# A change to a kernel

A Trainium2 kernel in Tile for eight cores. Each change is traced through the code before it is run; then its result is given, and at the end why.

## The inputs

From the reference program:

~~~python
kernel_name = 'mk_adaln_d1_jaxref_r2_d6423a'
~~~

The reference program's inputs, by name, type and shape, before any split over the cores:

~~~text
L0_attn_x: bfloat16 [2, 4096, 512]
L0_attn_wq: bfloat16 [512, 512]
L0_attn_wk: bfloat16 [512, 512]
L0_attn_wv: bfloat16 [512, 512]
L0_attn_wo: bfloat16 [512, 512]
L0_attn_wg1: bfloat16 [512, 128]
L0_attn_wg2: bfloat16 [128, 512]
L0_attn_norm_w: bfloat16 [512]
L0_ffn_W_r: bfloat16 [512, 512]
L0_ffn_W_k: bfloat16 [512, 512]
L0_ffn_W_v: bfloat16 [512, 512]
L0_ffn_mu_r: bfloat16 [512]
L0_ffn_mu_k: bfloat16 [512]
L0_c: bfloat16 [2, 512]
L0_wmod: bfloat16 [512, 3072]
~~~

## The kernel

This version passes the check below. Lines that stand in the diff are not repeated here, as marked.

~~~python
import numpy as np
import concourse.bass as bass
from concourse import mybir
from concourse.libnrt import (
    PhysicalAddress,
    get_dma_mask_from_physical,
    physical_to_logical_core_id,
)
A = mybir.AluOpType
AF = mybir.ActivationFunctionType
BF = mybir.dt.bfloat16
F32 = mybir.dt.float32
U8 = mybir.dt.uint8
G8 = [list(range(8))]
PSUM = bass.MemoryType.PSUM
POOL = mybir.EngineType.Pool
SP = mybir.EngineType.SP
P = 128
E = 512
NP = 4
EPS = 1e-5
def input_shard_spec():
    return {
        "L0_attn_x": ("core_a", ("core_b", "hbm"), None),
        "L0_c": ("core_a", None),
    }
def _chip(arm):
    base = (int(arm) % 128) // 8 * 8
    return {physical_to_logical_core_id(base + k, arm.node_id_4) % 8: base + k for k in range(8)}
def _const_table():
    s = np.arange(128)[:, None]
    t = np.arange(32)[None, :]
    sm = s % 32
    ident = np.eye(128)
    m4 = (sm // 4 < t // 4)
# ... lines 36 to 42 stand in the diff
        b, j = divmod(pid, 4)
        for i in range(3):
            if i < j:
                tab[pid, 4 * b + i] = 1.0
            else:
                tab[pid, 8 + i] = 1.0
        if j > 0:
            tab[pid, 16 + pid - 1] = 1.0
    return np.tile(tab.reshape(1, 8 * 24), (128, 1))
def kernel(tc, ins, outs):
    nc = tc.nc
    out = outs[0]
    V, S, G, T = nc.vector, nc.scalar, nc.gpsimd, nc.tensor
    from contextlib import ExitStack
    with ExitStack() as es:
        cst = es.enter_context(tc.tile_pool(name="cst", bufs=1))
# ... lines 59 to 102 stand in the diff
            nc.sync.dma_start_transpose(out=t[:], in_=ins[nme][:, :])
# ... lines 104 to 173 stand in the diff
        for h in range(4):
            f = f2[:, h % 2, :]
# ... lines 176 to 184 stand in the diff
            off = 0
            n = 512
            while n >= 8:
                sv = src.rearrange("p (n two l) -> p n two l", two=2, l=2)
                dst = D[:, off : off + n] if n > 8 else D128[:, h, :]
                G.tensor_tensor(out=dst.rearrange("p (n l) -> p n l", l=2), in0=sv[:, :, 0, :], in1=sv[:, :, 1, :], op=A.mult)
# ... lines 191 to 226 stand in the diff
                    o, n = doffs[b]
                    d = Dbf[:, h, o : o + n]
                dv = d.rearrange("p (n two l) -> p n two l", two=2, l=2)
                nb = 256 // b
                q = QB[:, h, :].rearrange("p (n two i l) -> p n two i l", two=2, i=b, l=2)
                k = KB[:, h, :].rearrange("p (n two i l) -> p n two i l", two=2, i=b, l=2)
                dl = dv[:, :, 0, :].unsqueeze(2).to_broadcast([P, nb, b, 2])
# ... lines 234 to 312 stand in the diff
                    cp, cl = c % 4, c // 4
                    for i in (0, 2):
# ... lines 315 to 357 stand in the diff
            inc = cc.remote_dma_broadcast_einops(
# ... lines 359 to 382 stand in the diff
            V.tensor_scalar(out=sgn[:], in0=p[:], scalar1=0.0, scalar2=0.5, op0=A.is_ge, op1=A.subtract)
# ... lines 384 to 398 stand in the diff
            sf = s_[:].rearrange("p h v -> p (h v)")
            V.tensor_scalar(out=sf, in0=every[:, i].rearrange("p h v -> p (h v)"), scalar1=cm[:, i : i + 1], scalar2=None, op0=A.mult)
            V.scalar_tensor_tensor(out=sf, in0=every[:, 4 + i].rearrange("p h v -> p (h v)"), scalar=cm[:, 4 + i : 5 + i], in1=sf,
                                   op0=A.mult, op1=A.add)
            sel.append(s_)
        cur = sel[0][:, :, 0:P]
        for i in range(1, 3):
            dd = sb([P, 4], F32, tag="dd", bufs=2)
            V.tensor_scalar(out=dd[:], in0=sel[i][:, :, P], scalar1=cm[:, 8 + i : 9 + i], scalar2=None, op0=A.add)
            nxt = sb([P, 4, P], tag="sin", bufs=2)
            for h in range(4):
                V.scalar_tensor_tensor(out=nxt[:, h, :], in0=cur[:, h, :], scalar=dd[:, h : h + 1], in1=sel[i][:, h, 0:P],
# ... lines 411 to 462 stand in the diff
        with tc.collective(replica_groups=G8, shared_outs=[ev2[:]], sems=1) as cc:
# ... lines 464 to 538 stand in the diff
~~~

## The check

Each version is built for the chip and then run in the instruction-level simulator with its race detector on. The run must end, and the outputs must be finite and agree with the reference within bounds. A version can fail by a data race, a semaphore race, a deadlock, NaN or inf, wrong values, a read of memory that it has not written, or a refusal by the build. The simulator fills memory that was never written with NaN and refuses most reads of bytes that still belong to an earlier tile. Tile gives a tile its slot at its first write; tiles of one tag take their slots in the order in which the code first writes them, while other ready work may be reordered; a deadlock over slots is found when the kernel is built. The race detector takes semaphore waits and drains, with what follows from them, as order. Queue order serves between TensorE's matmuls and transposes, except in the row-tile case below; on another engine it does not order a compute instruction's write after an earlier compute instruction's read, whatever the distance. It also counts as data races, when nothing orders them, two engines on one PSUM bank and 32-partition quadrant, reads included; two matmuls from different row tiles of one tiling mode into one bank and quadrant; and two Pool instructions in which different Q7 cores both read or both write the same 16 partitions, the cores being counted from each operand's start partition. A wait on an engine's compute instruction covers its earlier compute instructions. Most reads of SBUF or PSUM bytes last written under another tensor's name are refused, padding included.

## Change 1, to the kernel above

~~~diff
--- before.py
+++ after.py
@@ -36,7 +36,9 @@
     m2 = (sm // 4 == t // 4) & (sm // 2 < t // 2)
     m1 = (sm // 2 == t // 2) & (sm < t)
     m0 = sm == t
-    return np.concatenate([ident, m4, m2, m1, m0], axis=1).astype(np.float32)
+    m8 = (sm // 8 < t // 8)
+    m4 = (sm // 8 == t // 8) & m4
+    return np.concatenate([ident, m4, m2, m1, m0, m8], axis=1).astype(np.float32)
 def _core_table():
     tab = np.zeros((8, 24), np.float32)
     for pid in range(8):
@@ -59,44 +61,47 @@
         wk_ = es.enter_context(tc.tile_pool(name="wk", bufs=1))
         mm = es.enter_context(tc.tile_pool(name="mm", bufs=1, space=PSUM))
         dr = es.enter_context(tc.tile_pool(name="dr", bufs=1, space=bass.MemoryType.DRAM))
-        def ps(shape, dt=F32, tag="mm", bufs=4):
-            return mm.tile(shape, dt, tag=tag, bufs=bufs, name=tag)
+        PB = {"mm": 3, "lv": 3, "tp": 2}
+        def ps(shape, dt=F32, tag="mm"):
+            return mm.tile(shape, dt, tag=tag, bufs=PB[tag], name=tag)
         def sb(shape, dt=BF, tag=None, bufs=1):
             return wk_.tile(shape, dt, tag=tag, bufs=bufs, name=tag)
+        def cols(ap, i):
+            return ap.rearrange("p k (cp t cl) -> p k cp t cl", cp=4, cl=2)[:, :, i // 2, :, i % 2]
+        x = sb([P, 8, E], tag="x")
+        xv = ins["L0_attn_x"][0, :, :].rearrange("(cl cp p) e -> cp p cl e", cl=2, cp=4)
+        for cp in range(4):
+            (nc.sync if cp % 2 == 0 else nc.scalar).dma_start(out=x[:, 2 * cp : 2 * cp + 2, :], in_=xv[cp])
         cT = cst.tile([P, 4], BF, name="cT")
-        nc.scalar.dma_start(out=cT[:], in_=ins["L0_c"][:, :].rearrange("o (k p) -> p (o k)", p=P))
+        nc.gpsimd.dma_start(out=cT[:], in_=ins["L0_c"][:, :].rearrange("o (k p) -> p (o k)", p=P))
         tab = nc.inline_tensor(_const_table(), name="ctab")
-        ctf = cst.tile([P, 256], F32, name="ctf")
+        ctf = cst.tile([P, 288], F32, name="ctf")
         nc.gpsimd.dma_start(out=ctf[:], in_=tab[:, :])
-        x = sb([P, 8, E], tag="x")
-        xv = ins["L0_attn_x"][0, :, :].rearrange("(cl cp th tl) e -> cp th tl cl e", cl=2, cp=4, th=2)
-        for i in range(8):
-            nc.sync.dma_start(out=x[:, i, :], in_=xv[i // 2, i % 2])
         wmv = ins["L0_wmod"][:, :].rearrange("(k p) n -> p k n", p=P)
         def load_w(name, shape_k, n, eng):
             t = cst.tile([P, shape_k, n], BF, name=name + "_s")
             eng.dma_start(out=t[:], in_=ins[name][:, :].rearrange("(k p) n -> p k n", p=P))
             return t
         def load_mod(m, eng):
-            t = sb([P, 4, E], tag="wmod", bufs=3)
-            eng.dma_start(out=t[:], in_=wmv[:, :, m * E : (m + 1) * E])
+            t = sb([P, 4, 2 * E], tag="wmod", bufs=2)
+            eng.dma_start(out=t[:], in_=wmv[:, :, m * E : (m + 2) * E])
             return t
-        mod_sa = load_mod(0, nc.scalar)
-        mod_ca = load_mod(1, nc.scalar)
+        mod01 = load_mod(0, nc.scalar)
         wkk = load_w("L0_attn_wk", 4, E, nc.sync)
         wq = load_w("L0_attn_wq", 4, E, nc.sync)
         wv = load_w("L0_attn_wv", 4, E, nc.sync)
-        wg1 = load_w("L0_attn_wg1", 4, P, nc.scalar)
-        wg2 = cst.tile([P, E], BF, name="wg2")
-        nc.scalar.dma_start(out=wg2[:], in_=ins["L0_attn_wg2"][:, :])
         vec = cst.tile([P, 3, 4], BF, name="vec")
         for j, nme in enumerate(("L0_attn_norm_w", "L0_ffn_mu_r", "L0_ffn_mu_k")):
-            nc.scalar.dma_start(out=vec[:, j, :], in_=ins[nme].rearrange("(k p) -> p k", p=P))
+            nc.gpsimd.dma_start(out=vec[:, j, :], in_=ins[nme].rearrange("(k p) -> p k", p=P))
         ctb = nc.inline_tensor(_core_table(), name="cotab")
         pid = nc.gpsimd.partition_id()
         cm = cst.tile([P, 24], F32, name="cm")
         nc.gpsimd.dma_start(out=cm[:], in_=ctb[:, bass.ds(pid * 24, 24)])
+        wg1 = load_w("L0_attn_wg1", 4, P, nc.sync)
+        wg2 = cst.tile([P, E], BF, name="wg2")
+        nc.sync.dma_start(out=wg2[:], in_=ins["L0_attn_wg2"][:, :])
         wo = load_w("L0_attn_wo", 4, E, nc.sync)
+        mod23 = load_mod(2, nc.sync)
         ffnT = {}
         for nme in ("L0_ffn_W_r", "L0_ffn_W_k", "L0_ffn_W_v"):
             t = cst.tile([P, 4, E], BF, name=nme + "_T")
@@ -104,70 +109,94 @@
             ffnT[nme] = t
         idb = cst.tile([P, P], BF, name="idb")
         V.tensor_copy(out=idb[:], in_=ctf[:, 0:128])
-        msk = cst.tile([P, 4, 8, 32], U8, name="msk")
-        for r in range(1, 4):
-            V.tensor_copy(
-                out=msk[:, r], in_=ctf[:, 128 + 32 * r : 160 + 32 * r].unsqueeze(1).to_broadcast([P, 8, 32])
-            )
-        mulm = cst.tile([P, 16, 32], F32, name="mulm")
-        V.tensor_copy(out=mulm[:], in_=ctf[:, 128:160].unsqueeze(1).to_broadcast([P, 16, 32]))
-        vecf = cst.tile([P, 3, 4], F32, name="vecf")
-        V.tensor_copy(out=vecf[:], in_=vec[:])
+        mhalf = cst.tile([P, 1], F32, name="mhalf")
+        V.memset(mhalf[:], -0.5)
+        onesE = cst.tile([P, P], BF, name="onesE")
+        G.memset(onesE[:], -1.0 / E)
+        m32 = cst.tile([P, 4, 8, 32], U8, name="m32")
+        m8 = cst.tile([P, 8, 32], U8, name="m8")
+        diagm = cst.tile([P, 8, 32], F32, name="diagm")
         sg = cst.tile([P, 4], BF, name="sg")
         S.activation(out=sg[:], in_=cT[:], func=AF.Sigmoid)
         sc = cst.tile([P, 4], BF, name="sc")
         V.tensor_tensor(out=sc[:], in0=cT[:], in1=sg[:], op=A.mult)
-        scb = cst.tile([P, 4, P], BF, name="scb")
-        V.tensor_copy(out=scb[:], in_=sc[:].unsqueeze(2).to_broadcast([P, 4, P]))
         modp = cst.tile([P, 4, 4], F32, name="modp")
-        def mod_part(slot, wt, plus1):
+        def mod_part(slot, wt, off, plus1):
             p = ps([P, 4])
             for et in range(4):
                 for k in range(4):
-                    T.matmul(p[:, et : et + 1], lhsT=wt[:, k, et * P : (et + 1) * P], rhs=sc[:, k : k + 1],
+                    T.matmul(p[:, et : et + 1], lhsT=wt[:, k, off + et * P : off + (et + 1) * P], rhs=sc[:, k : k + 1],
                              start=(k == 0), stop=(k == 3))
             V.tensor_scalar(out=modp[:, slot, :], in0=p[:], scalar1=1.0 if plus1 else 0.0, scalar2=None, op0=A.add)
-        mod_part(0, mod_sa, False)
-        mod_part(1, mod_ca, True)
-        mhalf = cst.tile([P, 1], F32, name="mhalf")
-        V.memset(mhalf[:], -0.5)
-        def ln_norm(dst, src, eps):
-            st = sb([P, 6], F32, tag="st", bufs=6)
+        def moments(s1, s2, eps):
+            m = sb([P, 1], F32, tag="mn", bufs=8)
+            G.tensor_scalar(out=m[:], in0=s1, scalar1=1.0 / E, scalar2=None, op0=A.mult)
+            t1 = sb([P, 1], F32, tag="t1", bufs=8)
+            G.tensor_scalar(out=t1[:], in0=m[:], scalar1=m[:], scalar2=eps, op0=A.mult, op1=A.subtract)
+            v = sb([P, 1], F32, tag="va", bufs=8)
+            G.tensor_scalar(out=v[:], in0=s2, scalar1=1.0 / E, scalar2=t1[:], op0=A.mult, op1=A.subtract)
+            rs = sb([P, 1], F32, tag="rs", bufs=8)
+            G.tensor_tensor(out=rs[:], in0=v[:], in1=mhalf[:], op=A.pow)
+            return m[:], rs[:]
+        def sumsq(src):
+            q = sb([P, 1], F32, tag="sq", bufs=8)
+            jk = sb([P, E], tag="jk", bufs=2)
+            S.activation(out=jk[:], in_=src, func=AF.Square, accum_out=q[:])
+            return q[:]
+        def stat_act(src, eps):
+            s1 = sb([P, 1], F32, tag="s1", bufs=8)
+            jk = sb([P, E], tag="jk", bufs=2)
+            S.activation(out=jk[:], in_=src, func=AF.Identity, accum_out=s1[:])
+            return moments(s1[:], sumsq(src), eps)
+        def stat_dve(src, eps):
+            st = sb([P, 6], F32, tag="st", bufs=4)
             V.bn_stats(out=st[:], in_=src)
-            mv = sb([P, 2], F32, tag="mv", bufs=6)
+            mv = sb([P, 2], F32, tag="mv", bufs=8)
             V.bn_aggr(out=mv[:], in_=st[:])
-            rs = sb([P, 1], F32, tag="rs", bufs=6)
-            ve = sb([P, 1], F32, tag="ve", bufs=6)
+            ve = sb([P, 1], F32, tag="va", bufs=8)
             G.tensor_scalar(out=ve[:], in0=mv[:, 1:2], scalar1=eps, scalar2=None, op0=A.add)
+            rs = sb([P, 1], F32, tag="rs", bufs=8)
             G.tensor_tensor(out=rs[:], in0=ve[:], in1=mhalf[:], op=A.pow)
-            V.tensor_scalar(out=dst, in0=src, scalar1=mv[:, 0:1], scalar2=rs[:], op0=A.subtract, op1=A.mult)
+            return mv[:, 0:1], rs[:]
+        def norm(dst, src, m, rs):
+            V.tensor_scalar(out=dst, in0=src, scalar1=m, scalar2=rs, op0=A.subtract, op1=A.mult)
         hT_ = sb([P, 4, 1026], tag="hT")
         hT = hT_[:, :, 0:1024]
+        xns = []
+        for i in range(8):
+            m, rs = (stat_act if i in (2, 3, 6) else stat_dve)(x[:, i, :], EPS)
+            xn = sb([P, E], tag="xn", bufs=6)
+            norm(xn[:], x[:, i, :], m, rs)
+            xns.append(xn)
+            if i == 0:
+                mod_part(0, mod01, 0, False)
+                mod_part(1, mod01, E, True)
         for half in range(2):
-            xns = []
-            for i in range(4 * half, 4 * half + 4):
-                xn = sb([P, E], tag="xn", bufs=5)
-                ln_norm(xn[:], x[:, i, :], EPS)
-                xns.append(xn)
             for et in range(4):
-                tp = ps([P, E], BF)
-                for q, xn in enumerate(xns):
-                    T.transpose(tp[:, q * P : (q + 1) * P], xn[:, et * P : (et + 1) * P], idb[:])
-                S.activation(out=hT[:, et, half * 512 : half * 512 + 512], in_=tp[:], func=AF.Identity,
-                             scale=modp[:, 1, et : et + 1], bias=modp[:, 0, et : et + 1])
+                tp = ps([P, 4, P], BF, tag="tp")
+                for q in range(4):
+                    T.transpose(tp[:, q, :], xns[4 * half + q][:, et * P : (et + 1) * P], idb[:])
+                dst = hT[:, et, half * 512 : half * 512 + 512].rearrange("p (cp t cl) -> p cp cl t", cp=2, cl=2)
+                srcp = tp[:].rearrange("p (cp cl) t -> p cp cl t", cp=2)
+                if et % 2 == 0:
+                    S.activation(out=dst, in_=srcp, func=AF.Identity, scale=modp[:, 1, et : et + 1], bias=modp[:, 0, et : et + 1])
+                else:
+                    V.tensor_scalar(out=dst, in0=srcp, scalar1=modp[:, 1, et : et + 1], scalar2=modp[:, 0, et : et + 1],
+                                    op0=A.mult, op1=A.add)
         KB = sb([P, 4, 1024], tag="KB")
-        QR = sb([P, 4, 1024], tag="QR")
-        QB = sb([P, 4, 1024], tag="QB")
+        QX = sb([P, 2, 4, 1024], tag="QX")
+        QR, QB = QX[:, 0], QX[:, 1]
         ab = sb([P, 4, 1024], tag="ab")
         Dbf = sb([P, 4, 1024], tag="Dbf")
         D128 = cst.tile([P, 4, 8], F32, name="D128")
-        def proj(w, m, half):
-            p = ps([P, E])
+        Af = sb([P, 4, 8, P], tag="Af")
+        G.memset(Af[:], 0.0)
+        def proj(w, m, half, tag="mm"):
+            p = ps([P, E], tag=tag)
             for k in range(4):
                 T.matmul(p[:], lhsT=w[:, k, m * P : (m + 1) * P], rhs=hT[:, k, half * 512 : half * 512 + 512],
                          start=(k == 0), stop=(k == 3))
             return p
-        D32s = []
         f2 = sb([P, 2, 1024], F32, tag="f")
         a2 = sb([P, 2, 1024], F32, tag="a")
         D2 = sb([P, 2, 1024], F32, tag="D")
@@ -176,9 +205,9 @@
             for half in range(2):
                 p = proj(wkk, h, half)
                 S.activation(out=f2[:, h % 2, half * 512 : half * 512 + 512], in_=p[:], func=AF.Sigmoid, scale=-1.0)
-            G.tensor_scalar(out=KB[:, h, :], in0=f, scalar1=-1.0, scalar2=1.0, op0=A.mult, op1=A.add)
             a = a2[:, h % 2, :]
             V.scalar_tensor_tensor(out=a, in0=f, scalar=0.5, in1=f, op0=A.is_equal, op1=A.subtract)
+            V.tensor_scalar(out=KB[:, h, :], in0=f, scalar1=-1.0, scalar2=1.0, op0=A.mult, op1=A.add)
             S.activation(out=ab[:, h, :], in_=a, func=AF.Copy)
             D = D2[:, h % 2, :]
             src = a
@@ -191,36 +220,32 @@
                 src = dst
                 off += n
                 n //= 2
-            S.activation(out=Dbf[:, h, 0:512], in_=D[:, 0:512], func=AF.Copy)
-            S.activation(out=Dbf[:, h, 512:1008], in_=D[:, 512:1008], func=AF.Copy)
+            S.activation(out=Dbf[:, h, 0:1008], in_=D[:, 0:1008], func=AF.Copy)
+        for r in range(1, 4):
+            G.tensor_copy(out=m32[:, r], in_=ctf[:, 128 + 32 * r : 160 + 32 * r].unsqueeze(1).to_broadcast([P, 8, 32]))
+        G.tensor_copy(out=m32[:, 0], in_=ctf[:, 128:160].unsqueeze(1).to_broadcast([P, 8, 32]))
+        G.tensor_copy(out=m8[:], in_=ctf[:, 256:288].unsqueeze(1).to_broadcast([P, 8, 32]))
+        G.tensor_copy(out=diagm[:], in_=ctf[:, 224:256].unsqueeze(1).to_broadcast([P, 8, 32]))
+        vecf = cst.tile([P, 3, 4], F32, name="vecf")
+        G.tensor_copy(out=vecf[:], in_=vec[:])
         for h in range(4):
             for half in range(2):
                 p = proj(wq, h, half)
                 S.activation(out=QR[:, h, half * 512 : half * 512 + 512], in_=p[:], func=AF.Silu)
-        hTv = hT.rearrange("p k (cp t cl) -> p k cp t cl", cp=4, cl=2)
-        Vt = sb([P, 8, E], tag="Vt")
-        for c in range(8):
-            p = ps([P, E])
-            for k in range(4):
-                T.matmul(p[:], lhsT=hTv[:, k, c % 4, :, c // 4], rhs=wv[:, k, :], start=(k == 0), stop=(k == 3))
-            S.activation(out=Vt[:, c, :], in_=p[:], func=AF.Copy)
-        for h in range(4):
             V.tensor_tensor(out=QB[:, h, :], in0=QR[:, h, :], in1=ab[:, h, :], op=A.mult)
         KBv = KB[:].rearrange("p h (cp t cl) -> p h cp t cl", cp=4, cl=2)
-        QBv = QB[:].rearrange("p h (cp t cl) -> p h cp t cl", cp=4, cl=2)
-        QRv = QR[:].rearrange("p h (cp t cl) -> p h cp t cl", cp=4, cl=2)
+        QXv = QX[:].rearrange("p a h (cp t cl) -> p a h cp t cl", cp=4, cl=2)
+        QBv = QXv[:, 1]
         Ad = sb([P, 4, 8, 32], tag="Ad")
-        Af = sb([P, 4, 8, P], tag="Af")
-        G.memset(Af[:], 0.0)
-        doffs = {1: None}
+        doffs = {}
         off, n, b = 0, 512, 2
         while b <= 64:
             doffs[b] = (off, n)
             off += n
             n //= 2
             b *= 2
-        def update(b):
-            for h in range(4):
+        def update(b, hp):
+            for h in (2 * hp, 2 * hp + 1):
                 if b == 1:
                     d = ab[:, h, :]
                 else:
@@ -234,79 +259,60 @@
                 drr = dv[:, :, 1, :].unsqueeze(2).to_broadcast([P, nb, b, 2])
                 V.tensor_tensor(out=q[:, :, 1], in0=q[:, :, 1], in1=dl, op=A.mult)
                 V.tensor_tensor(out=k[:, :, 0], in0=k[:, :, 0], in1=drr, op=A.mult)
-        def lvl32(Qv, hp, p, extra=False):
+        def lvl(p, hp):
             for hh in range(2):
                 h = 2 * hp + hh
                 for c in range(8):
                     cp, cl = c % 4, c // 4
                     for i in range(4):
                         T.matmul(p[32 * i : 32 * i + 32, hh, c, :], lhsT=KBv[:, h, cp, 32 * i : 32 * i + 32, cl],
-                                 rhs=Qv[:, h, cp, 32 * i : 32 * i + 32, cl], start=True, stop=True,
+                                 rhs=QBv[:, h, cp, 32 * i : 32 * i + 32, cl], start=True, stop=True,
                                  tile_position=(0, 32 * i))
-        pdiag = [ps([P, 2, 8, 32], tag="lv", bufs=4) for _ in range(2)]
+        def merge(p, hp, mask):
+            for hh in range(2):
+                V.copy_predicated(out=Ad[:, 2 * hp + hh], mask=mask, data=p[:, hh])
         for hp in range(2):
-            lvl32(QRv, hp, pdiag[hp])
-        p1 = []
+            for h in (2 * hp, 2 * hp + 1):
+                p = ps([P, 8, 2, 32], tag="lv")
+                for c in range(8):
+                    cp, cl = c % 4, c // 4
+                    for i in range(4):
+                        T.matmul(p[32 * i : 32 * i + 32, c], lhsT=KBv[:, h, cp, 32 * i : 32 * i + 32, cl],
+                                 rhs=QXv[:, :, h, cp, 32 * i : 32 * i + 32, cl], start=True, stop=True,
+                                 tile_position=(0, 32 * i))
+                V.tensor_tensor(out=Ad[:, h], in0=p[:, :, 0], in1=diagm[:], op=A.mult)
+                V.copy_predicated(out=Ad[:, h], mask=m32[:, 2], data=p[:, :, 1])
+            update(1, hp)
+        for b, r in ((2, 1), (4, 0)):
+            for hp in range(2):
+                p = ps([P, 2, 8, 32], tag="lv")
+                lvl(p, hp)
+                update(b, hp)
+                merge(p, hp, m32[:, r])
+        p8 = []
         for hp in range(2):
-            p = ps([P, 2, 8, 32], tag="lv", bufs=4)
-            lvl32(QBv, hp, p)
-            p1.append(p)
-        mf = mulm[:]
-        Adv = Ad[:].rearrange("p (hp hh) c t -> p hp (hh c) t", hp=2)
-        mdiag = msk[:, 3]
-        mk16 = cst.tile([P, 4, 16, 32], U8, name="mk16")
-        for r in range(1, 4):
-            V.tensor_copy(out=mk16[:, r, 0:8], in_=msk[:, r])
-            V.tensor_copy(out=mk16[:, r, 8:16], in_=msk[:, r])
-        diagm = cst.tile([P, 16, 32], F32, name="diagm")
-        V.tensor_copy(out=diagm[:], in_=ctf[:, 224:256].unsqueeze(1).to_broadcast([P, 16, 32]))
-        def pv(p):
-            return p[:].rearrange("p a c t -> p (a c) t")
+            p = ps([P, 2, 8, 32], tag="lv")
+            lvl(p, hp)
+            update(8, hp)
+            p8.append(p)
         for hp in range(2):
-            V.tensor_tensor(out=Adv[:, hp], in0=pv(pdiag[hp]), in1=diagm[:], op=A.mult)
+            p = p8[hp]
+            for hh in range(2):
+                h = 2 * hp + hh
+                for c in range(8):
+                    cp, cl = c % 4, c // 4
+                    for i in range(4):
+                        T.matmul(p[32 * i : 32 * i + 16, hh, c, 16:32],
+                                 lhsT=KBv[:, h, cp, 32 * i : 32 * i + 16, cl],
+                                 rhs=QBv[:, h, cp, 32 * i + 16 : 32 * i + 32, cl], start=True, stop=True,
+                                 tile_position=(0, 32 * i))
+            update(16, hp)
+            merge(p, hp, m8[:])
+            for i in range(4):
+                G.tensor_copy(out=Af[32 * i : 32 * i + 32, 2 * hp : 2 * hp + 2, :, 32 * i : 32 * i + 32],
+                              in_=Ad[32 * i : 32 * i + 32, 2 * hp : 2 * hp + 2])
         for hp in range(2):
-            V.copy_predicated(out=Adv[:, hp], mask=mk16[:, 2], data=pv(p1[hp]))
-        update(1)
-        for hp in range(2):
-            p = ps([P, 2, 8, 32], tag="lv", bufs=4)
-            lvl32(QBv, hp, p)
-            V.copy_predicated(out=Adv[:, hp], mask=mk16[:, 1], data=pv(p))
-        update(2)
-        p4 = []
-        for hp in range(2):
-            p = ps([P, 2, 8, 32], tag="lv", bufs=4)
-            lvl32(QBv, hp, p)
-            p4.append(p)
-        update(4)
-        for h in range(4):
-            p = p4[h // 2]
-            for c in range(8):
-                cp, cl = c % 4, c // 4
-                for (r0, rn, c0, cn) in ((0, 24, 24, 8), (0, 8, 8, 8)):
-                    for i in range(4):
-                        T.matmul(p[32 * i + r0 : 32 * i + r0 + rn, h % 2, c, c0 : c0 + cn],
-                                 lhsT=KBv[:, h, cp, 32 * i + r0 : 32 * i + r0 + rn, cl],
-                                 rhs=QBv[:, h, cp, 32 * i + c0 : 32 * i + c0 + cn, cl], start=True, stop=True,
-                                 tile_position=(0, 32 * i))
-        update(8)
-        for h in range(4):
-            p = p4[h // 2]
-            for c in range(8):
-                cp, cl = c % 4, c // 4
-                for i in range(4):
-                    T.matmul(p[32 * i : 32 * i + 16, h % 2, c, 16:32],
-                             lhsT=KBv[:, h, cp, 32 * i : 32 * i + 16, cl],
-                             rhs=QBv[:, h, cp, 32 * i + 16 : 32 * i + 32, cl], start=True, stop=True,
-                             tile_position=(0, 32 * i))
-        mk4 = cst.tile([P, 16, 32], U8, name="mk4")
-        V.tensor_copy(out=mk4[:], in_=ctf[:, 128:160].unsqueeze(1).to_broadcast([P, 16, 32]))
-        for hp in range(2):
-            V.copy_predicated(out=Adv[:, hp], mask=mk4[:], data=pv(p4[hp]))
-        for i in range(4):
-            V.tensor_copy(out=Af[32 * i : 32 * i + 32, :, :, 32 * i : 32 * i + 32], in_=Ad[32 * i : 32 * i + 32])
-        update(16)
-        for hp in range(2):
-            p = ps([P, 2, 8, 32], tag="lv", bufs=4)
+            p = ps([P, 2, 8, 32], tag="lv")
             for hh in range(2):
                 h = 2 * hp + hh
                 for c in range(8):
@@ -315,43 +321,53 @@
                         T.matmul(p[32 * i : 32 * i + 32, hh, c, :], lhsT=KBv[:, h, cp, 32 * i : 32 * i + 32, cl],
                                  rhs=QBv[:, h, cp, 32 * i + 32 : 32 * i + 64, cl], start=True, stop=True,
                                  tile_position=(0, 32 * i))
+            update(32, hp)
             for i in (0, 2):
                 S.activation(out=Af[32 * i : 32 * i + 32, 2 * hp : 2 * hp + 2, :, 32 * i + 32 : 32 * i + 64],
                              in_=p[32 * i : 32 * i + 32], func=AF.Copy)
-        update(32)
-        for h in range(4):
-            p = ps([64, 8, 64], tag="lv", bufs=4)
-            for c in range(8):
-                cp, cl = c % 4, c // 4
-                for i in range(2):
-                    T.matmul(p[32 * i : 32 * i + 32, c, :], lhsT=KBv[:, h, cp, 32 * i : 32 * i + 32, cl],
-                             rhs=QBv[:, h, cp, 64:128, cl], start=True, stop=True, tile_position=(0, 32 * i))
-            S.activation(out=Af[0:64, h, :, 64:128], in_=p[:], func=AF.Copy)
-        update(64)
+        for hp in range(2):
+            for h in (2 * hp, 2 * hp + 1):
+                p = ps([64, 8, 64], tag="lv")
+                for c in range(8):
+                    cp, cl = c % 4, c // 4
+                    for i in range(2):
+                        T.matmul(p[32 * i : 32 * i + 32, c, :], lhsT=KBv[:, h, cp, 32 * i : 32 * i + 32, cl],
+                                 rhs=QBv[:, h, cp, 64:128, cl], start=True, stop=True, tile_position=(0, 32 * i))
+                S.activation(out=Af[0:64, h, :, 64:128], in_=p[:], func=AF.Copy)
+            update(64, hp)
+        Vt = sb([P, 8, E], tag="Vt")
+        for c in range(8):
+            i = (c % 4) * 2 + c // 4
+            p = ps([P, E])
+            for k in range(4):
+                T.matmul(p[:], lhsT=cols(hT, i)[:, k], rhs=wv[:, k, :], start=(k == 0), stop=(k == 3))
+            S.activation(out=Vt[:, c, :], in_=p[:], func=AF.Copy)
         Sst = sb([P, 8, 4, P], tag="Sst")
         Dpre = cst.tile([P, 4, 9], F32, name="Dpre")
-        V.memset(Dpre[:, :, 0:1], 1.0)
+        G.memset(Dpre[:, :, 0:1], 1.0)
         D128v = D128[:].rearrange("p h (cp cl) -> p h cl cp", cl=2)
         for c in range(8):
-            V.tensor_tensor(out=Dpre[:, :, c + 1 : c + 2], in0=Dpre[:, :, c : c + 1],
+            G.tensor_tensor(out=Dpre[:, :, c + 1 : c + 2], in0=Dpre[:, :, c : c + 1],
                             in1=D128v[:, :, c // 4, c % 4 : c % 4 + 1], op=A.mult)
         mine = sb([P, 4, P + 2], tag="mine")
-        V.memset(Sst[:, 0], 0.0)
+        G.tensor_copy(out=mine[:, :, P : P + 2], in_=Dpre[:, :, 8:9].to_broadcast([P, 4, 2]))
         for c in range(8):
             cp, cl = c % 4, c // 4
-            tp = ps([P, 4, P], BF)
+            tp = ps([P, 4, P], BF, tag="tp")
             for h in range(4):
                 T.transpose(tp[:, h, :], KBv[:, h, cp, :, cl], idb[:])
             kt = sb([P, 4, P], tag="kt", bufs=3)
             S.activation(out=kt[:], in_=tp[:], func=AF.Copy)
-            u = ps([P, 4, P])
+            u = ps([P, 4, P], tag="lv")
             for h in range(4):
                 T.matmul(u[:, h, :], lhsT=kt[:, h, :], rhs=Vt[:, c, h * P : (h + 1) * P], start=True, stop=True)
+            if c == 0:
+                S.activation(out=Sst[:, 1], in_=u[:], func=AF.Copy)
+                continue
             for h in range(4):
                 dst = Sst[:, c + 1, h, :] if c < 7 else mine[:, h, 0:P]
                 V.scalar_tensor_tensor(out=dst, in0=Sst[:, c, h, :], scalar=D128v[:, h, cl, cp : cp + 1], in1=u[:, h, :],
                                        op0=A.mult, op1=A.add)
-        V.tensor_copy(out=mine[:, :, P : P + 2], in_=Dpre[:, :, 8:9].to_broadcast([P, 4, 2]))
         every = sb([P, 8, 4, P + 2], tag="D")
         with tc.collective(replica_groups=G8, shared_outs=[every[:]], sems=1) as cc:
             (rv,) = cc.sems
@@ -359,24 +375,22 @@
                 every[:].rearrange("p r h v -> p r (h v)"), mine[:].rearrange("p h v -> p (h v)"),
                 remote_sem=rv, repeat="R p f -> S p R f")
             cc.wait_inc(rv, inc, acquire=[every[:]])
-        g1T = cst.tile([P, 1024], BF, name="g1T")
+        g1T = cst.tile([P, 1, 1024], BF, name="g1T")
         for half in range(2):
+            p = proj(wg1, 0, half)
+            S.activation(out=g1T[:, 0, half * 512 : half * 512 + 512], in_=p[:], func=AF.Copy)
+        gate = sb([P, 8, E], tag="a")
+        for i in range(8):
+            p = ps([P, E])
+            T.matmul(p[:], lhsT=cols(g1T[:], i)[:, 0], rhs=wg2[:], start=True, stop=True)
+            S.activation(out=gate[:, i, :], in_=p[:], func=AF.Tanh, scale=0.5)
+        mod45 = load_mod(4, nc.sync)
+        scb = cst.tile([P, 4, P], BF, name="scb")
+        G.tensor_copy(out=scb[:], in_=sc[:].unsqueeze(2).to_broadcast([P, 4, P]))
+        def bcast_row(wt, off, scl):
             p = ps([P, E])
             for k in range(4):
-                T.matmul(p[:], lhsT=wg1[:, k, :], rhs=hT[:, k, half * 512 : half * 512 + 512], start=(k == 0), stop=(k == 3))
-            S.activation(out=g1T[:, half * 512 : half * 512 + 512], in_=p[:], func=AF.Copy)
-        g1v = g1T[:].rearrange("p (cp t cl) -> p cp t cl", cp=4, cl=2)
-        gate = sb([P, 8, E], tag="a")
-        for c in range(8):
-            p = ps([P, E])
-            T.matmul(p[:], lhsT=g1v[:, c % 4, :, c // 4], rhs=wg2[:], start=True, stop=True)
-            S.activation(out=gate[:, c, :], in_=p[:], func=AF.Tanh, scale=0.5)
-        wT = {}
-        m = load_mod(2, nc.scalar)
-        def bcast_row(wt, scl):
-            p = ps([P, E])
-            for k in range(4):
-                T.matmul(p[:], lhsT=scb[:, k, :], rhs=wt[:, k, :], start=(k == 0), stop=(k == 3))
+                T.matmul(p[:], lhsT=scb[:, k, :], rhs=wt[:, k, off : off + E], start=(k == 0), stop=(k == 3))
             mag = sb([P, E], F32, tag="mag")
             S.activation(out=mag[:], in_=p[:], func=AF.Abs, scale=scl)
             sgn = sb([P, E], F32, tag="sgn")
@@ -384,15 +398,30 @@
             g = sb([P, E], BF, tag="gv", bufs=2)
             V.scalar_tensor_tensor(out=g[:], in0=mag[:], scalar=0.25 * scl, in1=sgn[:], op0=A.max, op1=A.mult)
             return g
-        ga = bcast_row(m, 2.0)
+        ga = bcast_row(mod23, 0, 2.0)
         for k in range(4):
-            G.tensor_tensor(out=wo[:, k, :], in0=wo[:, k, :], in1=ga[:], op=A.mult)
-        mod_part(2, load_mod(3, nc.scalar), False)
-        mod_part(3, load_mod(4, nc.scalar), True)
-        gbh = bcast_row(load_mod(5, nc.scalar), 1.0)
+            V.scalar_tensor_tensor(out=wo[:, k, :], in0=wo[:, k, :], scalar=vecf[:, 0, k : k + 1], in1=ga[:], op0=A.mult, op1=A.mult)
+        pc = ps([P, E])
+        for k in range(4):
+            T.matmul(pc[:], lhsT=onesE[:], rhs=wo[:, k, :], start=(k == 0), stop=(k == 3))
+        wc = cst.tile([P, 4, E], BF, name="wc")
+        for k in range(4):
+            V.tensor_tensor(out=wc[:, k, :], in0=wo[:, k, :], in1=pc[:], op=A.add)
+        mod_part(2, mod23, E, False)
+        mod_part(3, mod45, 0, True)
+        gbh = bcast_row(mod45, E, 1.0)
         WvT = ffnT["L0_ffn_W_v"]
         for k in range(4):
             G.tensor_tensor(out=WvT[:, k, :], in0=WvT[:, k, :], in1=gbh[:], op=A.mult)
+        Dpb = cst.tile([P, 4, 8], BF, name="Dpb")
+        G.tensor_copy(out=Dpb[:].rearrange("p h (cp cl) -> p h cl cp", cl=2),
+                      in_=Dpre[:, :, 0:8].rearrange("p h (cl cp) -> p h cl cp", cl=2))
+        QC = sb([P, 4, 1024], tag="Dbf")
+        QCv = QC[:].rearrange("p h (cp t cl) -> p h cp t cl", cp=4, cl=2)
+        for h in range(4):
+            V.tensor_tensor(out=QCv[:, h], in0=QBv[:, h],
+                            in1=Dpb[:, h, :].rearrange("p (cp cl) -> p cp cl", cl=2).unsqueeze(2).to_broadcast([P, 4, P, 2]),
+                            op=A.mult)
         sel = []
         for i in range(3):
             s_ = sb([P, 4, P + 2], tag="sel", bufs=3)
@@ -411,52 +440,47 @@
                                        op0=A.mult, op1=A.add)
             cur = nxt[:]
         sin = cur
-        Dpb = cst.tile([P, 4, 8], BF, name="Dpb")
-        V.tensor_copy(out=Dpb[:].rearrange("p h (cp cl) -> p h cl cp", cl=2),
-                      in_=Dpre[:, :, 0:8].rearrange("p h (cl cp) -> p h cl cp", cl=2))
-        QC = sb([P, 4, 1024], tag="Dbf")
-        QCv = QC[:].rearrange("p h (cp t cl) -> p h cp t cl", cp=4, cl=2)
-        for h in range(4):
-            V.tensor_tensor(out=QCv[:, h], in0=QBv[:, h],
-                            in1=Dpb[:, h, :].rearrange("p (cp cl) -> p cp cl", cl=2).unsqueeze(2).to_broadcast([P, 4, P, 2]),
-                            op=A.mult)
         onT = sb([P, 4, 1024], tag="f")
-        onTv = onT[:].rearrange("p k (cp t cl) -> p k cp t cl", cp=4, cl=2)
-        def attn_out(c):
-            cp, cl = c % 4, c // 4
-            o = ps([P, 4, P])
+        h2 = sb([P, 4, 1026], tag="hT")
+        def attn_out(i):
+            cp, cl = i // 2, i % 2
+            c = cl * 4 + cp
+            o = ps([P, 4, P], tag="lv")
             for h in range(4):
                 T.matmul(o[:, h, :], lhsT=Af[:, h, c, :], rhs=Vt[:, c, h * P : (h + 1) * P], start=True, stop=False)
                 if c > 0:
                     T.matmul(o[:, h, :], lhsT=QBv[:, h, cp, :, cl], rhs=Sst[:, c, h, :], start=False, stop=False)
                 T.matmul(o[:, h, :], lhsT=QCv[:, h, cp, :, cl], rhs=sin[:, h, :], start=False, stop=True)
             y = sb([P, E], tag="y", bufs=3)
-            V.scalar_tensor_tensor(out=y[:], in0=gate[:, c, :], scalar=1.0, in1=o[:].rearrange("p h v -> p (h v)"), op0=A.add, op1=A.mult)
-            on = sb([P, E], tag="on", bufs=3)
-            ln_norm(on[:], y[:], EPS * 1024.0)
-            tp = ps([P, 4, P], BF)
+            s1 = sb([P, 1], F32, tag="s1", bufs=8)
+            V.scalar_tensor_tensor(out=y[:], in0=gate[:, i, :], scalar=1.0, in1=o[:].rearrange("p h v -> p (h v)"),
+                                   op0=A.add, op1=A.mult, accum_out=s1[:])
+            tp = ps([P, 4, P], BF, tag="tp")
             for et in range(4):
-                T.transpose(tp[:, et, :], on[:, et * P : (et + 1) * P], idb[:])
-            for et in range(4):
-                S.activation(out=onTv[:, et, cp, :, cl], in_=tp[:, et, :], func=AF.Copy, scale=vecf[:, 0, et : et + 1])
-        h2 = sb([P, 4, 1026], tag="hT")
-        def post(i):
+                T.transpose(tp[:, et, :], y[:, et * P : (et + 1) * P], idb[:])
+            S.activation(out=cols(onT[:], i), in_=tp[:], func=AF.Copy)
+            _, rs = moments(s1[:], sumsq(y[:]), EPS * 1024.0)
             p = ps([P, E])
             for k in range(4):
-                T.matmul(p[:], lhsT=onT[:, k, i * P : (i + 1) * P], rhs=wo[:, k, :], start=(k == 0), stop=(k == 3))
-            V.tensor_tensor(out=x[:, i, :], in0=p[:], in1=x[:, i, :], op=A.add)
-            xn = sb([P, E], tag="xn", bufs=5)
-            ln_norm(xn[:], x[:, i, :], EPS)
-            tp = ps([P, 4, P], BF)
+                T.matmul(p[:], lhsT=cols(onT[:], i)[:, k], rhs=wc[:, k, :], start=(k == 0), stop=(k == 3))
+            s2 = sb([P, 1], F32, tag="s1", bufs=8)
+            V.scalar_tensor_tensor(out=x[:, i, :], in0=p[:], scalar=rs, in1=x[:, i, :], op0=A.mult, op1=A.add, accum_out=s2[:])
+            m, rs2 = moments(s2[:], sumsq(x[:, i, :]), EPS)
+            xn = sb([P, E], tag="xn", bufs=6)
+            norm(xn[:], x[:, i, :], m, rs2)
+            return xn
+        def ln2_out(cp, xa, xb):
             for et in range(4):
-                T.transpose(tp[:, et, :], xn[:, et * P : (et + 1) * P], idb[:])
-            for et in range(4):
-                S.activation(out=h2[:, et, 2 + i * P : 2 + (i + 1) * P], in_=tp[:, et, :], func=AF.Identity,
-                             scale=modp[:, 3, et : et + 1], bias=modp[:, 2, et : et + 1])
-        attn_out(3)
-        attn_out(7)
-        post(6)
-        post(7)
+                tp = ps([P, 2, P], BF, tag="tp")
+                for q, xn in enumerate((xa, xb)):
+                    T.transpose(tp[:, q, :], xn[:, et * P : (et + 1) * P], idb[:])
+                dst = h2[:, et, 2 + cp * 256 : 2 + cp * 256 + 256].rearrange("p (t cl) -> p cl t", cl=2)
+                S.activation(out=dst, in_=tp[:], func=AF.Identity, scale=modp[:, 3, et : et + 1], bias=modp[:, 2, et : et + 1])
+        def attn_pair(cp):
+            xb = attn_out(2 * cp + 1)
+            xa = attn_out(2 * cp)
+            ln2_out(cp, xa, xb)
+        attn_pair(3)
         last = cst.tile([P, 4], BF, name="last")
         V.tensor_copy(out=last[:], in_=h2[:, :, 1025])
         ev2 = cst.tile([P, 8, 4], BF, name="ev2")
@@ -464,75 +488,89 @@
             (rv,) = cc.sems
             inc = cc.remote_dma_broadcast_einops(ev2[:], last[:], remote_sem=rv, repeat="R p f -> S p R f")
             cc.wait_inc(rv, inc, acquire=[ev2[:]])
-        for cp in range(3):
-            attn_out(cp)
-            attn_out(cp + 4)
-            post(2 * cp)
-            post(2 * cp + 1)
-        em = cst.tile([P, 8, 4], F32, name="em")
-        V.tensor_tensor(out=em[:], in0=ev2[:], in1=cm[:, 16:24].unsqueeze(2).to_broadcast([P, 8, 4]), op=A.mult)
-        prev = cst.tile([P, 4], F32, name="prev")
-        V.tensor_reduce(out=prev[:], in_=em[:].rearrange("p r k -> p k r"), op=A.add, axis=mybir.AxisListType.X)
-        V.tensor_copy(out=h2[:, :, 0], in_=prev[:])
-        V.tensor_copy(out=h2[:, :, 1], in_=h2[:, :, 1024])
         dif = sb([P, 4, 1024], tag="ab")
-        xr = sb([P, 4, 1024], tag="QR")
+        xrk = sb([P, 2, 4, 1024], tag="QX")
+        xr, ka = xrk[:, 0], xrk[:, 1]
         xk = sb([P, 4, 1024], tag="KB")
-        ka = sb([P, 4, 1024], tag="QB")
         WrT, WkT = ffnT["L0_ffn_W_r"], ffnT["L0_ffn_W_k"]
-        bigd = dr.tile([8, 4, P, 2 * E], BF, name="bigd")
-        ot = sb([P, 8, E], tag="Vt")
-        ov = out[:, :, :].rearrange("b (j cl cp th tl) e -> (b j) cp th tl cl e", j=4, cl=2, cp=4, th=2)
-        for half in range(2):
-            cs = slice(half * 512, half * 512 + 512)
+        bigd = dr.tile([4, 2, 8, P, E], BF, name="bigd")
+        ot = sb([P, 8, E], tag="Vt_o")
+        ov = out[:, :, :].rearrange("b (j cl cp p) e -> cp cl (b j) p e", j=4, cl=2, cp=4)
+        def prev_row():
+            em = cst.tile([P, 8, 4], F32, name="em")
+            V.tensor_tensor(out=em[:], in0=ev2[:], in1=cm[:, 16:24].unsqueeze(2).to_broadcast([P, 8, 4]), op=A.mult)
+            prev = cst.tile([P, 4], F32, name="prev")
+            V.tensor_reduce(out=prev[:], in_=em[:].rearrange("p r k -> p k r"), op=A.add, axis=mybir.AxisListType.X)
+            V.tensor_copy(out=h2[:, :, 0], in_=prev[:])
+            V.tensor_copy(out=h2[:, :, 1], in_=h2[:, :, 1024])
+        def ffn_k(cp):
+            cs = slice(cp * 256, cp * 256 + 256)
+            cur_ = h2[:, :, 2 + cp * 256 : 2 + cp * 256 + 256]
+            prv = h2[:, :, cp * 256 : cp * 256 + 256]
+            V.tensor_tensor(out=dif[:, :, cs], in0=cur_, in1=prv, op=A.subtract)
+            for (dst, j) in ((xk, 2), (xr, 1)):
+                for k in range(4):
+                    V.tensor_scalar(out=dst[:, k, cs], in0=dif[:, k, cs], scalar1=vecf[:, j, k : k + 1], scalar2=None, op0=A.mult)
+                V.tensor_tensor(out=dst[:, :, cs], in0=dst[:, :, cs], in1=prv, op=A.add)
+            for mp in range(2):
+                p = ps([P, 2, 256])
+                for mq in range(2):
+                    m_ = 2 * mp + mq
+                    for k in range(4):
+                        T.matmul(p[:, mq, :], lhsT=WkT[:, k, m_ * P : (m_ + 1) * P], rhs=xk[:, k, cs], start=(k == 0), stop=(k == 3))
+                rl = sb([P, 2, 256], tag="rl", bufs=2)
+                S.activation(out=rl[:], in_=p[:], func=AF.Relu)
+                V.tensor_tensor(out=ka[:, 2 * mp : 2 * mp + 2, cs], in0=rl[:], in1=rl[:], op=A.mult)
+        def ffn_o(i):
+            p = ps([P, E])
             for k in range(4):
-                cur_ = h2[:, k, 2 + half * 512 : 2 + half * 512 + 512]
-                prv = h2[:, k, half * 512 : half * 512 + 512]
-                V.tensor_tensor(out=dif[:, k, cs], in0=cur_, in1=prv, op=A.subtract)
-                for (dst, j) in ((xk, 2), (xr, 1)):
-                    V.tensor_scalar(out=dst[:, k, cs], in0=dif[:, k, cs], scalar1=vecf[:, j, k : k + 1], scalar2=None, op0=A.mult)
-                    V.tensor_tensor(out=dst[:, k, cs], in0=dst[:, k, cs], in1=prv, op=A.add)
-            for m_ in range(4):
-                p = ps([P, E])
-                for k in range(4):
-                    T.matmul(p[:], lhsT=WkT[:, k, m_ * P : (m_ + 1) * P], rhs=xk[:, k, cs], start=(k == 0), stop=(k == 3))
-                rl = sb([P, E], tag="rl", bufs=3)
-                S.activation(out=rl[:], in_=p[:], func=AF.Relu)
-                V.tensor_tensor(out=ka[:, m_, cs], in0=rl[:], in1=rl[:], op=A.mult)
-            for i in range(4 * half, 4 * half + 4):
-                p = ps([P, E])
-                for k in range(4):
-                    T.matmul(p[:], lhsT=xr[:, k, i * P : (i + 1) * P], rhs=WrT[:, k, :], start=(k == 0), stop=(k == 3))
-                r = sb([P, E], tag="r", bufs=3)
-                S.activation(out=r[:], in_=p[:], func=AF.Tanh, scale=0.5)
-                p2 = ps([P, E])
-                for k in range(4):
-                    T.matmul(p2[:], lhsT=ka[:, k, i * P : (i + 1) * P], rhs=WvT[:, k, :], start=(k == 0), stop=(k == 3))
-                w = sb([P, E], tag="w", bufs=3)
-                V.scalar_tensor_tensor(out=w[:], in0=r[:], scalar=1.0, in1=p2[:], op0=A.add, op1=A.mult)
-                V.tensor_tensor(out=ot[:, i, :], in0=w[:], in1=x[:, i, :], op=A.add)
-        with tc.collective(replica_groups=G8, shared_outs=[bigd[:]], sems=4) as cc:
-            for pc in range(4):
-                for arm in tc.SwitchCoreId([POOL], n=128):
+                T.matmul(p[:], lhsT=cols(xr, i)[:, k], rhs=WrT[:, k, :], start=(k == 0), stop=(k == 3))
+            r = sb([P, E], tag="r", bufs=3)
+            S.activation(out=r[:], in_=p[:], func=AF.Tanh, scale=0.5)
+            p2 = ps([P, E], tag="lv")
+            for k in range(4):
+                T.matmul(p2[:], lhsT=cols(ka, i)[:, k], rhs=WvT[:, k, :], start=(k == 0), stop=(k == 3))
+            w = sb([P, E], tag="y", bufs=3)
+            V.scalar_tensor_tensor(out=w[:], in0=r[:], scalar=1.0, in1=p2[:], op0=A.add, op1=A.mult)
+            V.tensor_tensor(out=ot[:, i, :], in0=w[:], in1=x[:, i, :], op=A.add)
+        with tc.collective(replica_groups=G8, shared_outs=[bigd[:]], sems=8) as cc:
+            def send(slots):
+                for arm in tc.SwitchCoreId([POOL, SP], n=128):
                     rank = arm.logical % 8
                     chip = _chip(arm)
                     me = int(arm) % 128
-                    if rank != 0:
-                        pa = PhysicalAddress.from_phys(chip[0])
-                        cc.remote_dma(bigd[rank, pc], ot[:, 2 * pc : 2 * pc + 2, :].rearrange("p a e -> p (a e)"),
-                                      remote_sem=cc.sems[pc], pid=pa.pnc, routing_id=pa.rid,
-                                      dma_engine_mask=get_dma_mask_from_physical(me, chip[0]))
-                    else:
-                        if pc == 0:
-                            cc.wait_entry_barrier(synchronizes=[bigd[:]])
-                        tot = sum(bin(get_dma_mask_from_physical(chip[k], me)).count("1") for k in range(1, 8))
-                        cc.wait_inc(cc.sems[pc], tot, acquire=[bigd[:, pc]])
-        for arm in tc.SwitchCoreId([SP], n=128):
-            if arm.logical % 8 == 0:
-                for pc in range(4):
-                    for q in range(2):
-                        nc.sync.dma_start(out=ov[0, pc, q], in_=ot[:, 2 * pc + q, :])
-                    for r in range(1, 8):
-                        bv = bigd[r, pc].rearrange("(tl cl) (q e) -> q tl cl e", cl=2, q=2)
-                        for q in range(2):
-                            nc.sync.dma_start(out=ov[r, pc, q], in_=bv[q])
+                    for i in slots:
+                        cp, cl = i // 2, i % 2
+                        if rank != 0:
+                            pa = PhysicalAddress.from_phys(chip[0])
+                            cc.remote_dma(bigd[cp, cl, rank], ot[:, i, :],
+                                          remote_sem=cc.sems[i], pid=pa.pnc, routing_id=pa.rid,
+                                          dma_engine_mask=get_dma_mask_from_physical(me, chip[0]))
+                        else:
+                            if i == 0:
+                                cc.wait_entry_barrier(synchronizes=[bigd[:]])
+                            tot = sum(bin(get_dma_mask_from_physical(chip[k], me)).count("1") for k in range(1, 8))
+                            cc.wait_inc(cc.sems[i], tot, acquire=[bigd[cp, cl]])
+                            nc.sync.dma_start(out=ov[cp, cl, 0], in_=ot[:, i, :])
+                            nc.sync.dma_start(out=ov[cp, cl, 1:8], in_=bigd[cp, cl, 1:8])
+            attn_pair(0)
+            attn_pair(1)
+            prev_row()
+            ffn_k(0)
+            ffn_o(0)
+            ffn_o(1)
+            send((0, 1))
+            attn_pair(2)
+            ffn_k(1)
+            ffn_o(2)
+            ffn_o(3)
+            send((2, 3))
+            ffn_k(2)
+            ffn_k(3)
+            ffn_o(4)
+            ffn_o(5)
+            send((4, 5))
+            ffn_o(6)
+            send((6,))
+            ffn_o(7)
+            send((7,))
~~~

### Trace

1. The diff, hunk by hunk.
   - Tables: `m8` is added, `m4` is narrowed, and `ctf` grows to 288 columns.
   - Pools: PSUM tags become mm 3, lv 3, tp 2. `x` is loaded as 128-partition chunk rows. `wmod` becomes two slots of 8 KiB.
   - Layer norm: statistics move to `stat_act`, `stat_dve` and `moments`. `xn` gets 6 slots for eight tiles.
   - `QX` `[P, 2, 4, 1024]` replaces tags QR and QB. Masks are built on Pool.
   - Levels: `update(b, hp)` runs per head pair, with `lvl`, `merge` and a `p8` pair. The Af block copies move to Pool.
   - `Vt` moves later. Dpre goes to Pool and u to lv. The c=0 state is a copy.
   - `wc` folds the norm weight and mean into `wo`. `gate` is indexed by i.
   - `attn_out`, `ln2_out` and `attn_pair` replace `attn_out` and `post`.
   - Tail: `xrk` takes tag QX, `ot` takes tag Vt_o, and the collective has 8 semaphores. Attention pairs 0, 1, 2 are interleaved with `ffn_k`, `ffn_o` and `send`.

2. Tables. The concatenation gives m4 at 128:160, m2 at 160:192, m1 at 192:224, m0 at 224:256 and m8 at 256:288. `m32[:, 0]` reads 128:160, r=1 reads m2 and r=2 reads m1, while `diagm` reads m0. The indices agree.

3. PSUM. 3+3+2 = 8 banks. `[P, 2, 8, 32]` and `[P, 8, 2, 32]` in F32 are 512 words, one bank each; a bf16 `[P, 4, P]` is padded to one bank. This fits.

4. SBUF, in bytes per partition.
   - cst: weights 16384+12288+2048, ctf 1152, wc 4096, g1T 2048, scb 1024, m32 1024, diagm 1024, m8 256, idb and onesE 512, small tiles about 1100. This is about 42950.
   - wk: x 8192, wmod 16384, statistics about 1920, jk 2048, hT 8208, xn 6144, KB 8192, QX 16384. Then ab, Dbf, Af, f and a take 40960, D 8320, Ad 2048, Vt and Sst 16384, mine 1040, kt 3072. Then mag, sgn and gv take 6144, sel 3120, dd 64, sin 2048, y 3072, Vt_o 8192, rl 2048, r 3072. This is about 167050.
   - The total is about 210000, against about 208 KiB usable in the Trainium skill's SBUF page. It fits narrowly.

5. The first `xn` loop. Eight tiles are made on 6 slots before any transpose appears in the code. Can xn 6 block? Its `norm` waits for xn 0, which is freed by the four transposes of half 0. Those need only xn 0..3 and a tp slot, and no tag orders them behind xn 6. Other ready work may pass, so this closes.

6. Level order. QB starts as QR*ab. Trip one serves m0 and m1, then `update(1, hp)`. Then (2, m2) and (4, m4) follow, each with its update after `lvl`. `p8` is taken after `update(4)`, and its `[0:16, 16:32]` blocks are rewritten after `update(8)`. `merge` with m8 takes both. That is the required sequence. The two p8 tiles hold two lv slots, and the third serves nothing until hp 0 merges. No cycle appears.

7. Pool copies into Af. For i > 0, `G.tensor_copy(out=Af[32 * i : 32 * i + 32, ...` starts at partition 32, 64 or 96, so its cores are counted from there, while `G.memset(Dpre[:, :, 0:1], 1.0)` starts at 0. For i=3, core 0 writes 96-111; in the memset, core 6 does. The memset has no data dependency on the copy. Whether the builder inserts a wait for this pair is not shown by the printed lines. It remains a possible race, only on a kernel that gets built.

8. Tail reuse of tags. `sb` defaults to bufs=1, so QX has one slot. Who last uses the first tile QX? `QBv = QXv[:, 1]`, and `attn_out` reads it in `lhsT=QBv[:, h, cp, :, cl]` whenever c > 0. For `attn_pair(2)` the slots are i=5 (cp 2, cl 1, c=6) and i=4 (cp 2, cl 0, c=2). Both read QX. So QX is released only after attn_pair(2)'s matmuls.

9. Who takes the slot next? `xrk = sb([P, 2, 4, 1024], tag="QX")`, with `xr, ka = xrk[:, 0], xrk[:, 1]`. Its first write is in `ffn_k(0)`: `V.tensor_scalar(out=dst[:, k, cs], ...)` with dst = xr. In the code `ffn_k(0)`, `ffn_o(0)`, `ffn_o(1)` and `send((0, 1))` all stand before `attn_pair(2)`. The xr write must therefore wait for instructions that come later in the code. Before the change, xr and ka were first written after every `attn_out`, so the wait was satisfied.

10. Can attn_pair(2) simply be scheduled ahead, as the transposes were in step 5? Its first instruction on i=5 writes `o = ps([P, 4, P], tag="lv")`. Tag lv is written in code order, and the lv tiles just before it are p2 of `ffn_o(0)` and `ffn_o(1)`: `p2 = ps([P, E], tag="lv")`. p2 is written by `T.matmul(p2[:], lhsT=cols(ka, i)[:, k], ...)`, which reads ka, a part of xrk. So o for i=5 cannot be first written before p2 of ffn_o(1), p2 needs ka, ka needs the QX slot, and the QX slot needs the matmuls into o for i=5 and i=4. The cycle is closed. Three lv slots do not help, since the restriction is the order of first writes, not their number.

11. Second closures of the same cycle. Tag mm: `ffn_o(0)`'s p reads `cols(xr, i)` and precedes the mm tile that attn_out(5) writes after its y. Tag y: `w` of ffn_o(0) shares "y" with `y` of attn_out(5), and w needs p2. Each would block attn_pair(2) as well.

12. The other tags of the tail. xk on KB: KB is last read by the transposes and level matmuls before any attn_out, so it is free. dif on ab: last read by `update(1, hp)`. onT on f and h2 on hT: earlier readers only. `ot` on its own tag Vt_o avoids waiting on `Vt`, which attn_pair(2) still reads; QX received no such separation.

13. send and semaphores. cc.sems[i] for i 0..7 has one use each, and the entry barrier is taken at i=0. Output view `cp cl (b j) p e` matches `ov[cp, cl, 0]` and `ov[cp, cl, 1:8]`. Nothing here is met before the build fails on slots.

14. Forecast. The cycle of steps 8 to 10 holds on every schedule, because it rests on one QX slot and on the first-write order of tag lv. It is found when the kernel is built, ahead of any race from step 7. The expected first failure is a slot deadlock between `xrk` and `QX`.

Verdict before the run: it deadlocks (chance of passing: 4 in 100).

### Result

The version deadlocked.

~~~text
concourse.bass_interp.DeadlockException: Deadlock detected!
Tile QX_1853 (needed by I-2111, InstTensorScalarPtr from kernel.py::513) is waiting for a slot of tag 'QX' (without tag= or offset=, a tile's tag is its name) of pool 'wk' (bufs=1); all of that tag's slots are held by QX_342.
If the tiles on a line above must be live at the same time, raise bufs= for their tag or give some of them another tag.
Core 0, ins I-2115, InstTensorTensor from kernel.py::514 deadlocked waiting for instruction I-2112, InstTensorScalarPtr from kernel.py::513 to complete in instruction I-2115
Core 0, ins I-2115, InstTensorTensor from kernel.py::514 deadlocked waiting for instruction I-2114, InstTensorScalarPtr from kernel.py::513 to complete in instruction I-2115
Core 0, ins I-2141, InstMatmult from kernel.py::527 deadlocked waiting for instruction I-2115, InstTensorTensor from kernel.py::514 to complete in instruction I-2141
Core 0, ins I-2141, InstMatmult from kernel.py::527 deadlocked waiting for instruction I-2111, InstTensorScalarPtr from kernel.py::513 to complete in instruction I-2141
Core 0, ins I-2142, InstMatmult from kernel.py::527 deadlocked waiting for instruction I-2115, InstTensorTensor from kernel.py::514 to complete in instruction I-2142
Core 0, ins I-2142, InstMatmult from kernel.py::527 deadlocked waiting for instruction I-2112, InstTensorScalarPtr from kernel.py::513 to complete in instruction I-2142
Core 0, ins I-2142, InstMatmult from kernel.py::527 deadlocked waiting for instruction I-2141, InstMatmult from kernel.py::527 to start in instruction I-2142
Core 0, ins I-2143, InstMatmult from kernels/tile
~~~

## Trying a fix

Steps 8 to 10 hold: `QX_342` is the first `QX` tile, and `QX_1853` is `xrk`, whose first `xr` write is I-2111. Separate `xr` and `ka` tiles fit tag `wmod`: its two 8192-byte slots serve only modulation weights, whose last readers precede `attn_pair(3)` in the code.

~~~diff
--- before.py
+++ after.py
@@ -490,6 +490,6 @@
             cc.wait_inc(rv, inc, acquire=[ev2[:]])
         dif = sb([P, 4, 1024], tag="ab")
-        xrk = sb([P, 2, 4, 1024], tag="QX")
-        xr, ka = xrk[:, 0], xrk[:, 1]
+        xr = sb([P, 4, 1024], tag="wmod", bufs=2)[:]
+        ka = sb([P, 4, 1024], tag="wmod", bufs=2)[:]
         xk = sb([P, 4, 1024], tag="KB")
         WrT, WkT = ffnT["L0_ffn_W_r"], ffnT["L0_ffn_W_k"]
~~~

`xr` and `ka` now wait only for the readers of `mod23` and `mod45`, so `QX` can live through `attn_pair(2)` and the cycle opens. Five `wmod` tiles pass over two slots in code order, and the space total stays near 210000 bytes. The main risk is a fault the deadlock hid: the Pool copies into `Af` from partitions 32, 64 and 96 beside Pool work starting at 0. Chance of passing: 54 in 100.

The patched version passed the check.

The run confirms that separate `xr` and `ka` tiles on tag wmod open the ring within the space; the patched version was not run on a chip. The patch cures the fault for the check and keeps the interleaved tail. It gives up only the joint `xrk` tile. Moving `attn_pair(2)` ahead of `ffn_k(0)` would also open the ring, at the cost of that interleaving. The pass does not show which other tags would have served.

## Why change 1 failed

The deciding rule is that a tile waits for the last use of its slot's earlier tile, while tiles of one tag are first written in code order. The check's description gives the order of first writes. The message confirms the held slot; the lv link is read from the code. In the passing kernel before the change, every `attn_out` stood before the FFN writes into QR and QB.

On a chip. The build stops while the instructions are being ordered, so no program exists and nothing reaches a chip.

The trace in hindsight. Steps 8 to 10 decided it and hold. Step 11 is partly false: the orders it gives for tags mm and y are right, but it calls them "Second closures of the same cycle". In `attn_out(5)` the mm tile and `y` are written after the `o` matmuls that read `QBv`, so neither tag can by itself hold those reads, nor those of slot 4, whose `o` needs only a slot of tag lv. Step 6 is wrong in one clause, that the third lv slot "serves nothing until hp 0 merges": the next lv tile's first matmuls read `KB` and `QB` after `update(16, 0)`, which does not wait for that merge. Its finding that no cycle appears is not affected. Step 4's sum was not needed for the verdict. The patched version takes as much space as the failing one, so its pass bears out that the tiles fit, though not each term of the sum. The possible Pool race of step 7 was not borne out: its lines stand unchanged in the patched version, which passed the check.

To carry over. When code is interleaved so that a tile is first written, in code order, before the last reader of the earlier tile whose slot it needs, check whether that reader must follow something that depends on the new tile, for example through its data or through the code order of first writes in another tag.
